# A change to a kernel

A Trainium2 kernel in Tile for eight cores. Each change is traced through the code before it is run; then its result is given, and at the end why.

## The inputs

From the reference program:

~~~python
kernel_name = 'mk_decoder_postln_d1_seqx_r4_689a29'
~~~

The reference program's inputs, by name, type and shape, before any split over the cores:

~~~text
x: bfloat16 [8, 256, 512]
fside_S2_0: bfloat16 [256]
ctx_2048: bfloat16 [8, 256, 512]
L0_attn_q1_w: bfloat16 [512, 512]
L0_attn_k1_w: bfloat16 [512, 512]
L0_attn_q2_w: bfloat16 [512, 512]
L0_attn_k2_w: bfloat16 [512, 512]
L0_attn_v_w: bfloat16 [512, 512]
L0_attn_o_w: bfloat16 [512, 512]
L0_attn_lambda_param: bfloat16 [16]
L0_xattn_k: bfloat16 [32, 512]
L0_ffn_w1: bfloat16 [1365, 512]
L0_ffn_w3: bfloat16 [1365, 512]
L0_ffn_w2: bfloat16 [512, 1365]
~~~

## The kernel

This version passes the check below.

~~~python
import math
import concourse.bass as bass
import concourse.tile as tile
from concourse import mybir
from concourse.libnrt import PhysicalAddress, get_dma_mask_from_physical, logical_to_physical_core_id
BF = mybir.dt.bfloat16
F32 = mybir.dt.float32
U16 = mybir.dt.uint16
ACT = mybir.ActivationFunctionType
ALU = mybir.AluOpType
AX = mybir.AxisListType
P = 128
GROUPS = [list(range(8))]
HID = 1365
CH = 126
NCH = 11
HS = 6 * CH
HP = NCH * CH
REST = HID - HS - 4 * CH
W1O, W3O = 0, HS
FF = 2 * HS + 16
MAGIC = 192.0
def input_shard_spec():
    ax = ("core_a", "core_b", "hbm")
    return {
        "x": (ax, None, None),
        "ctx_2048": (ax, None, None),
        "L0_ffn_w1": (None, ("core_a", "core_b")),
        "L0_ffn_w3": (None, ("core_a", "core_b")),
        "L0_ffn_w2": (ax, None),
    }
def kernel(tc, ins, outs):
    nc = tc.nc
    out = outs[0]
    x_d, ctx_d = ins["x"], ins["ctx_2048"]
    skip_d, lam_d, kc_d = ins["fside_S2_0"], ins["L0_attn_lambda_param"], ins["L0_xattn_k"]
    w1_d, w3_d, w2_d = ins["L0_ffn_w1"], ins["L0_ffn_w3"], ins["L0_ffn_w2"]
    WN = ["q1", "k1", "q2", "k2", "v", "o"]
    w_d = {n: ins["L0_attn_%s_w" % n] for n in WN}
    scale = 1.0 / math.sqrt(32.0)
    def rev(ap):
        st = [list(q) for q in ap.ap]
        return bass.AP(ap.tensor, ap.offset + (st[-1][1] - 1) * st[-1][0], st[:-1] + [[-st[-1][0], st[-1][1]]])
    import contextlib
    with contextlib.ExitStack() as es:
        cp = es.enter_context(tc.sbuf_pool(name="const", bufs=1))
        wk = es.enter_context(tc.sbuf_pool(name="work", bufs=2))
        b8 = es.enter_context(tc.sbuf_pool(name="big8", bufs=3))
        psM = es.enter_context(tc.psum_pool(name="psM", bufs=8))
        dp = es.enter_context(tc.tile_pool(name="dram", bufs=1, space=bass.MemoryType.DRAM))
        wz = cp.tile([P, 512], BF, name="wz")
        nc.vector.memset(wz[:], 0.0)
        ident = cp.tile([P, P], BF, name="ident")
        nc.gpsimd.affine_select(out=ident[:], in_=wz[:, 0:P], compare_op=ALU.not_equal, fill=1.0, base=0,
                                pattern=[[-1, P]], channel_multiplier=1)
        warm = psM.tile([P, 512], F32, name="psm")
        for i in range(6):
            nc.tensor.matmul(warm[:], lhsT=wz[:, 0:P], rhs=wz[:], start=True, stop=True)
        x_sb = cp.tile([P, 2, 512], BF, name="x_sb")
        nc.sync.dma_start(out=x_sb[:], in_=x_d[0].rearrange("(t p) d -> p t d", p=P))
        wn = {}
        for g in range(3):
            t = b8.tile([P, 2, 4, 512], BF, name="wn%d" % g, tag="big8")
            for j in range(2):
                wn[WN[2 * g + j]] = t[:, j]
        for lo, hi in ((0, 1), (1, 4)):
            for n in WN[:5]:
                nc.sync.dma_start(out=wn[n][:, lo:hi],
                                  in_=w_d[n][lo * P:hi * P, :].rearrange("(c p) d -> p c d", p=P))
        pid = nc.sync.partition_id()
        w13s = []
        half = pid % 2
        for w, nm in ((w1_d, "w1s"), (w3_d, "w3s")):
            t = cp.tile([CH, 6, P], BF, name=nm)
            nc.gpsimd.memset(t[96:CH, 4, :], 0.0)
            nc.gpsimd.memset(t[:, 5, :], 0.0)
            nc.sync.dma_start(
                out=t[:, 0:4, :], in_=w[bass.ds(half * HS, 4 * CH), :].rearrange("(c p) d -> p c d", p=CH)
            )
            nc.sync.dma_start(out=t[0:REST, 4, :], in_=w[bass.ds(half * HS + 4 * CH, REST), :])
            nc.sync.dma_start(out=t[REST:CH, 4, :], in_=w[4 * CH + REST:5 * CH, :], cond=half < 1)
            nc.sync.dma_start(out=t[:, 5, :], in_=w[5 * CH:HS, :], cond=half < 1)
            w13s.append(t)
        w1s, w3s = w13s
        w2s = cp.tile([64, HP], BF, name="w2s")
        nc.vector.memset(w2s[:, HID:HP], 0.0)
        nc.sync.dma_start(out=w2s[:, 0:HID], in_=w2_d[:, :])
        nc.sync.dma_start(out=wn["o"], in_=w_d["o"].rearrange("(c p) d -> p c d", p=P))
        ctx_sb = cp.tile([P, 2, 512], BF, name="ctx_sb")
        nc.sync.dma_start(out=ctx_sb[:], in_=ctx_d[0].rearrange("(t p) d -> p t d", p=P))
        skip_sb = cp.tile([P, 2], BF, name="skip_sb")
        with nc.allow_non_contiguous_dma(reason="256 values"):
            nc.sync.dma_start(out=skip_sb[:], in_=skip_d.rearrange("(t p) -> p t", p=P))
        lam_sb = cp.tile([P, 16], BF, name="lam_sb")
        nc.sync.dma_start(out=lam_sb[:], in_=bass.AP(lam_d, 0, [[0, P], [1, 16]]))
        ksb = cp.tile([32, 512], BF, name="ksb")
        nc.sync.dma_start(out=ksb[:], in_=kc_d[:, :])
        krev = cp.tile([32, 640], BF, name="krev")
        nc.gpsimd.memset(krev[:, 512:640], 0.0)
        nc.gpsimd.tensor_copy(out=krev[:, 0:512], in_=rev(ksb[:]))
        kpad = dp.tile([32, 640], BF, name="kpad")
        nc.sync.dma_start(out=kpad[:], in_=krev[:])
        G = cp.tile([P, 32, 512], BF, name="G")
        x1rep = cp.tile([P, 16, 512], BF, name="x1rep")
        def load_g(g):
            kp = kpad[:]
            nc.sync.dma_start(
                out=G[:, 8 * g:8 * g + 8, :],
                in_=bass.AP(kp.tensor, kp.offset + 8 * g * 640, [[1, P], [640, 8], [1, 512]]),
            )
        load_g(0)
        load_g(1)
        def load_rest():
            for h2 in range(2):
                for j in range(8):
                    nc.sync.dma_start(
                        out=x1rep[64 * h2 + 8 * j:64 * h2 + 8 * j + 8, :, :],
                        in_=bass.AP(ctx_d, 8 * h2 * 512, [[512, 8], [16 * 512, 16], [1, 512]]),
                    )
            load_g(2)
            load_g(3)
        ones = cp.tile([P, P], BF, name="ones")
        nc.vector.memset(ones[:], 1.0)
        onesf = cp.tile([P, P], F32, name="onesf")
        nc.vector.memset(onesf[:], 1.0)
        Bs = cp.tile([P, 16], BF, name="Bs")
        nc.gpsimd.affine_select(out=Bs[:], in_=ones[:, 0:16], compare_op=ALU.is_ge, fill=0.0, base=0,
                                pattern=[[-8, 16]], channel_multiplier=1)
        nc.gpsimd.affine_select(out=Bs[:], in_=Bs[:], compare_op=ALU.is_ge, fill=0.0, base=7,
                                pattern=[[8, 16]], channel_multiplier=-1)
        Sel = cp.tile([P, 2, 32], BF, name="Sel")
        nc.vector.memset(Sel[:], 0.0)
        for pp in range(2):
            nc.vector.tensor_copy(out=Sel[:, pp, 16 * pp:16 * pp + 16], in_=Bs[:])
        BD = cp.tile([P, 16, 8], BF, name="BD")
        nc.vector.tensor_copy(out=BD[:], in_=Bs[:].unsqueeze(2).to_broadcast([P, 16, 8]))
        mhalf = cp.tile([P, 1], F32, name="mhalf")
        nc.vector.memset(mhalf[:], -0.5)
        mmag = cp.tile([P, 1], F32, name="mmag")
        nc.vector.memset(mmag[:], -MAGIC)
        pmag = cp.tile([P, 1], F32, name="pmag")
        nc.vector.memset(pmag[:], MAGIC)
        pick = cp.tile([P, 2, P], BF, name="pick")
        gate = cp.tile([P, 1], F32, name="gate")
        pk = cp.tile([P, 2], F32, name="pk")
        nc.vector.tensor_reduce(out=pk[:], in_=ident[:].rearrange("p (i z) -> p z i", z=32)[:, 0:2, :], axis=AX.X,
                                op=ALU.add)
        nc.vector.tensor_copy(out=pick[:], in_=pk[:].unsqueeze(2).to_broadcast([P, 2, P]))
        negm = []
        for i in range(4):
            t = cp.tile([P, P], BF, name="negm%d" % i)
            nc.vector.memset(t[:], 0.0)
            negm.append(t)
        def tr(o, i):
            k = i.shape[0]
            nc.tensor.transpose(o, i, ident[:k, :k])
        xT = cp.tile([P, 4, 256], BF, name="xT")
        ps = psM.tile([P, 4, 256], BF, name="psm")
        for t in range(2):
            for c in range(4):
                tr(ps[:, c, t * P:(t + 1) * P], x_sb[:, t, c * P:(c + 1) * P])
        nc.vector.tensor_copy(out=xT[:], in_=ps[:])
        qk = {n: cp.tile([P, 4, 256], BF, name="p_" + n) for n in WN[:4]}
        va = cp.tile([P, 2, 16, 33], BF, name="va")
        nc.vector.memset(va[:, :, :, 32:33], 1.0)
        def proj_transpose(names, ec):
            k = len(names)
            w = wk.tile([P, 2, 4, P], BF, name="wTc", bufs=4)
            if ec == 0:
                for j, n in enumerate(names):
                    ps = psM.tile([P, 4, P], BF, name="psm")
                    for dc in range(4):
                        tr(ps[:, dc, :], wn[n][:, ec, dc * P:(dc + 1) * P])
                    if j:
                        nc.vector.tensor_copy(out=w[:, j], in_=ps[:])
                    else:
                        nc.scalar.copy(out=w[:, j], in_=ps[:])
                return w
            ps = psM.tile([P, 2, 4, P], BF, name="psm")
            for j, n in enumerate(names):
                for dc in range(4):
                    tr(ps[:, j, dc, :], wn[n][:, ec, dc * P:(dc + 1) * P])
            if ec < 2 and names[0] != "q2":
                nc.scalar.copy(out=w[:, 0:k], in_=ps[:, 0:k])
            else:
                nc.vector.tensor_copy(out=w[:, 0:k], in_=ps[:, 0:k])
            return w
        def proj_apply(names, ec, w):
            if names == ("v",):
                pp = psM.tile([P, 256], F32, name="psm")
                for t in range(2):
                    for dc in range(4):
                        nc.tensor.matmul(pp[:, t * P:(t + 1) * P], lhsT=xT[:, dc, t * P:(t + 1) * P],
                                         rhs=w[:, 0, dc, :], start=(dc == 0), stop=(dc == 3))
                nc.scalar.copy(out=va[:, :, 4 * ec:4 * ec + 4, 0:32],
                               in_=pp[:].rearrange("p (t h e) -> p t h e", t=2, h=4))
            else:
                if ec:
                    both = psM.tile([P, 2, 256], F32, name="psm")
                    pps = [both[:, j] for j in range(2)]
                else:
                    pps = [psM.tile([P, 256], F32, name="psm")[:] for j in range(2)]
                for j in range(2):
                    for dc in range(4):
                        nc.tensor.matmul(pps[j], lhsT=w[:, j, dc, :], rhs=xT[:, dc, :], start=(dc == 0), stop=(dc == 3))
                for j, n in enumerate(names):
                    if j and ec == 0:
                        nc.vector.tensor_copy(out=qk[n][:, ec, :], in_=pps[j])
                    else:
                        nc.scalar.copy(out=qk[n][:, ec, :], in_=pps[j])
        NAMES = {"a": ("q1", "k1"), "b": ("q2", "k2"), "v": ("v",)}
        held = {}
        def projections(seq):
            for op in seq.split():
                kind, m, ec = op[0], op[1], int(op[2])
                if kind == "T":
                    held[m, ec] = proj_transpose(NAMES[m], ec)
                else:
                    proj_apply(NAMES[m], ec, held.pop((m, ec)))
                yield
        wTo = cp.tile([P, 4, 512], BF, name="wTo")
        def transpose_o():
            for half in range(2):
                ps = psM.tile([P, 2, 512], BF, name="psm")
                for dd in range(2):
                    dc = half * 2 + dd
                    for ec in range(4):
                        tr(ps[:, dd, ec * P:(ec + 1) * P], wn["o"][:, ec, dc * P:(dc + 1) * P])
                nc.vector.tensor_copy(out=wTo[:, 2 * half:2 * half + 2, :], in_=ps[:])
                yield
        sums = cp.tile([P, 4], F32, name="sums")
        sc = cp.tile([P, 4], F32, name="sc")
        s23 = cp.tile([P, 1], F32, name="s23")
        own = cp.tile([P, FF], BF, name="own")
        own2 = cp.tile([P, NCH * 64], BF, name="own2")
        nc.gpsimd.memset(sums[:], 0.0)
        nc.gpsimd.memset(own2[96:P, :], 0.0)
        nc.gpsimd.memset(own[:, 2 * HS:FF], 0.0)
        fw = cp.tile([P, 8, FF], BF, name="fw")
        fw2 = cp.tile([P, 8, NCH * 64], BF, name="fw2")
        def ffn_weights():
            shards = ((w1s, CH, 6 * P), (w3s, CH, 6 * P), (w2s, 64, HP))
            def flat(i):
                return shards[i][0][:].rearrange("p c d -> p (c d)") if i < 2 else shards[i][0][:]
            def magnitudes(i):
                n, f = shards[i][1:]
                junk = wk.tile([P, NCH * P], BF, name="junk", tag="gT")
                nc.vector.tensor_scalar(out=junk[:n, :f].bitcast(U16), in0=flat(i).bitcast(U16), scalar1=0x7FFF,
                                        scalar2=None, op0=ALU.bitwise_and)
                return junk
            def add_up(i, junk):
                n, f = shards[i][1:]
                m = P if i < 2 else CH
                for c in range(f // m):
                    nc.tensor.matmul(pss[0:m, i:i + 1], lhsT=junk[:n, c * m:c * m + m], rhs=ones[:n, 0:1],
                                     start=(c == 0), stop=(c == f // m - 1))
            def transposed(i):
                t, n, m = ((w1s, 6, CH), (w3s, 6, CH), (w2s, NCH, 64))[i]
                ps = psM.tile([P, n, m], BF, name="psm")
                for c in range(n):
                    if i < 2:
                        tr(ps[:, c, :], t[:, c, :])
                    else:
                        tr(ps[0:CH, c, :], t[:, CH * c:CH * c + CH])
                return ps
            def collect(i, ps):
                n, o = ((P, own[:, 0:HS]), (P, own[:, HS:2 * HS]), (CH, own2[0:CH, :]))[i]
                nc.scalar.activation(out=o, in_=ps[0:n].rearrange("p a b -> p (a b)"), func=ACT.Identity,
                                     bias=mmag[0:n, :])
            def ternary(i):
                n = shards[i][1]
                v = flat(i)
                nc.vector.tensor_scalar(out=v, in0=v, scalar1=rsc[:n, i:i + 1], scalar2=MAGIC, op0=ALU.mult, op1=ALU.add)
                nc.vector.tensor_scalar(out=v, in0=v, scalar1=MAGIC - 1, scalar2=MAGIC + 1, op0=ALU.max, op1=ALU.min)
            s_own = cp.tile([1, 4], F32, name="s_own")
            s_all = cp.tile([1, 8, 4], F32, name="s_all")
            with tc.collective(replica_groups=GROUPS, shared_outs=[s_all[:]], sems=1, stream="s") as cc:
                j0 = magnitudes(0)
                yield
                pss = psM.tile([P, 4], F32, name="psm")
                add_up(0, j0)
                j1 = magnitudes(1)
                yield
                add_up(1, j1)
                j2 = magnitudes(2)
                yield
                add_up(2, j2)
                yield
                nc.vector.tensor_copy(out=sums[:, 0:2], in_=pss[:, 0:2])
                nc.vector.tensor_copy(out=sums[0:CH, 2:3], in_=pss[0:CH, 2:3])
                yield
                nc.tensor.matmul(pss[0:1, :], lhsT=onesf[:, 0:1], rhs=sums[:], start=True, stop=True)
                yield
                nc.vector.tensor_copy(out=s_own[:], in_=pss[0:1, :])
                inc = cc.remote_dma_broadcast_einops(s_all[:], s_own[:], remote_sem=cc.sems[0], repeat="R p f -> S p R f")
                cc.wait_inc(cc.sems[0], inc, acquire=[s_all[:]])
                nc.gpsimd.memset(G[:, 16:32:8, 0:1], 0.0)
                nc.gpsimd.memset(x1rep[:, 0, 0:1], 0.0)
                load_rest()
            yield
            with tc.collective(replica_groups=GROUPS, shared_outs=[fw[:], fw2[:]], sems=2, stream="w") as cc:
                s_red = cp.tile([1, 4], F32, name="s_red")
                nc.vector.tensor_reduce(out=s_red[:], in_=s_all[:].rearrange("p r f -> p f r"), axis=AX.X, op=ALU.add)
                yield
                psr = psM.tile([P, 4], F32, name="psm")
                nc.tensor.matmul(psr[:], lhsT=onesf[0:1, :], rhs=s_red[:], start=True, stop=True)
                yield
                nc.vector.tensor_scalar(out=sc[:], in0=psr[:], scalar1=1.0 / (HID * 512), scalar2=None, op0=ALU.mult)
                rsc = cp.tile([P, 4], F32, name="rsc")
                nc.vector.reciprocal(out=rsc[:, 0:3], in_=sc[:, 0:3])
                nc.vector.tensor_tensor(out=s23[:], in0=sc[:, 1:2], in1=sc[:, 2:3], op=ALU.mult)
                yield
                ternary(0)
                yield
                ternary(1)
                yield
                collect(0, transposed(0))
                yield
                collect(1, transposed(1))
                inc = cc.remote_dma_broadcast_einops(fw[:], own[:], remote_sem=cc.sems[0], repeat="R p f -> S p R f")
                cc.wait_inc(cc.sems[0], inc, acquire=[fw[:]])
                yield
                ternary(2)
                yield
                ps = transposed(2)
                yield
                collect(2, ps)
                inc = cc.remote_dma_broadcast_einops(fw2[:], own2[:], remote_sem=cc.sems[1], repeat="R p f -> S p R f")
                cc.wait_inc(cc.sems[1], inc, acquire=[fw2[:]])
            yield
        x2e = cp.tile([P, 2, 4, P, 8], BF, name="x2e")
        ctxs = cp.tile([P, 2, 512], BF, name="ctxs")
        cT = cp.tile([P, 2, 4, P], BF, name="cT")
        skf = cp.tile([P, 2], F32, name="skf")
        def ctx_layouts():
            ps = psM.tile([P, 2, 4, P], BF, name="psm")
            for t in range(2):
                for c in range(4):
                    tr(ps[:, t, c, :], ctx_sb[:, t, c * P:(c + 1) * P])
            nc.scalar.copy(out=cT[:], in_=ps[:])
            nc.vector.tensor_copy(out=skf[:], in_=skip_sb[:])
            for t in range(2):
                nc.vector.tensor_scalar(out=ctxs[:, t], in0=ctx_sb[:, t], scalar1=skf[:, t:t + 1], scalar2=None,
                                        op0=ALU.mult)
            for t in range(2):
                for c in range(4):
                    nc.gpsimd.tensor_copy(out=x2e[:, t, c], in_=cT[:, t, c].unsqueeze(2).to_broadcast([P, P, 8]))
                    yield
        class Norm:
            def __init__(self, *ys, act=False):
                self.ys, self.act = ys, act
                k = len(ys)
                self.st = wk.tile([P, k, 6], F32, name="st%d" % k)
                for i in range(k):
                    self.stats(i)
            def stats(self, i):
                nc.vector.bn_stats(out=self.st[:, i], in_=self.ys[i])
                if i < len(self.ys) - 1:
                    return
                self.mv = wk.tile([P, 2], F32, name="mv")
                nc.vector.bn_aggr(out=self.mv[:], in_=self.st[:].rearrange("p k s -> p (k s)"))
                ve = wk.tile([P, 1], F32, name="ve")
                nc.vector.tensor_scalar(out=ve[:], in0=self.mv[:, 1:2], scalar1=1e-5, scalar2=None, op0=ALU.add)
                self.rs = wk.tile([P, 1], F32, name="rs")
                nc.gpsimd.tensor_tensor(out=self.rs[:], in0=ve[:], in1=mhalf[:], op=ALU.pow)
                if self.act:
                    self.nb = wk.tile([P, 1], F32, name="nb")
                    nc.gpsimd.tensor_scalar(out=self.nb[:], in0=self.mv[:, 0:1], scalar1=self.rs[:], scalar2=-1.0,
                                            op0=ALU.mult, op1=ALU.mult)
            def on_dve(self, o, y):
                nc.vector.tensor_scalar(out=o, in0=y, scalar1=self.mv[:, 0:1], scalar2=self.rs[:], op0=ALU.subtract,
                                        op1=ALU.mult)
            def on_act(self, o, y):
                nc.scalar.activation(out=o, in_=y, func=ACT.Identity, scale=self.rs[:], bias=self.nb[:])
            def apply(self, o):
                self.on_act(o, self.ys[0])
        x1ns, x2ns, atts, zss, x2Ts, gTs, xvs, aTs, vTs, norms = ({} for _ in range(10))
        for t in range(2):
            atts[t] = wk.tile([P, 512], BF, name="att")
        class Pair:
            def __init__(self, k, ec, t, i0):
                self.k, self.ec, self.t, self.i0 = k, ec, t, i0
                self.tq = slice(t * P, (t + 1) * P)
            def scores(self, other):
                s1 = [psM.tile([P, 2, 256], F32, name="psm") for _ in range(2)]
                for a in range(2):
                    for i in range(2):
                        rg = slice(32 * (self.i0 + i), 32 * (self.i0 + i) + 32)
                        nc.tensor.matmul(s1[i][:, a, :], lhsT=qk["q%d" % (a + 1)][rg, self.ec, self.tq],
                                         rhs=qk["k%d" % (a + 1)][rg, self.ec, :], start=True, stop=True)
                        yield
                self.nm = negm[self.k % 4]
                for i in range(2):
                    if i and other:
                        other.combine()
                    c = 32 * (self.i0 + i)
                    nc.vector.tensor_reduce(out=self.nm[:, c:c + 2], in_=s1[i][:], axis=AX.X, op=ALU.max, negate=True)
            def maxes(self):
                pst = psM.tile([P, P], BF, name="psm")
                tr(pst[:], self.nm[:])
                self.nmT = wk.tile([P, P], BF, name="nmT", bufs=3)
                nc.scalar.copy(out=self.nmT[:], in_=pst[:])
            def probs(self):
                s2 = [psM.tile([P, 2, 2, P], F32, name="psm") for _ in range(2)]
                for a in range(2):
                    for kc in range(2):
                        for i in range(2):
                            rg = slice(32 * (self.i0 + i), 32 * (self.i0 + i) + 32)
                            nc.tensor.matmul(s2[i][:, a, kc, :],
                                             lhsT=qk["k%d" % (a + 1)][rg, self.ec, kc * P:(kc + 1) * P],
                                             rhs=qk["q%d" % (a + 1)][rg, self.ec, self.tq], start=True, stop=False)
                            if i:
                                yield
                        for i in range(2):
                            r = 32 * (self.i0 + i)
                            nc.tensor.matmul(s2[i][:, a, kc, :], lhsT=pick[r:r + 2, a, :],
                                             rhs=self.nmT[r:r + 2, :], start=False, stop=True)
                self.s2 = s2
            def exps(self, lo=0, hi=2):
                if lo == 0:
                    self.pT = wk.tile([P, 2, 2, 2, P], BF, name="pT", bufs=3)
                for i in range(lo, hi):
                    nc.scalar.activation(out=self.pT[:, i], in_=self.s2[i][:], func=ACT.Exp, scale=scale)
            def values(self, bank):
                av = bank[:, P:P + 132].rearrange("p (a i e) -> p a i e", a=2, i=2)
                h0 = 4 * self.ec + self.i0
                for i in range(2):
                    for a in range(2):
                        for kc in range(2):
                            nc.tensor.matmul(av[:, a, i, :], lhsT=self.pT[:, i, a, kc, :],
                                             rhs=va[:, kc, h0 + i, :], start=(kc == 0), stop=(kc == 1))
                rc = wk.tile([P, 2, 2], F32, name="rc")
                nc.vector.reciprocal(out=rc[:], in_=av[:, :, :, 32])
                self.av, self.rc, self.h0 = av, rc, h0
            def combine(self):
                av, rc, h0 = self.av, self.rc, self.h0
                tm = wk.tile([P, 2, 2, 32], F32, name="tm", bufs=3)
                nc.vector.tensor_tensor(out=tm[:], in0=av[:, :, :, 0:32],
                                        in1=rc[:].unsqueeze(3).to_broadcast([P, 2, 2, 32]), op=ALU.mult)
                nc.gpsimd.tensor_tensor(out=tm[:, 1], in0=tm[:, 1],
                                        in1=lam_sb[:, h0:h0 + 2].unsqueeze(2).to_broadcast([P, 2, 32]), op=ALU.mult)
                nc.gpsimd.tensor_tensor(out=atts[self.t][:, h0 * 32:h0 * 32 + 64].rearrange("p (i e) -> p i e", i=2),
                                        in0=tm[:, 0], in1=tm[:, 1], op=ALU.subtract)
        def out_transpose(t):
            pst = psM.tile([P, 4, P], BF, name="psm")
            for c in range(4):
                tr(pst[:, c, :], atts[t][:, c * P:(c + 1) * P])
            aTs[t] = wk.tile([P, 4, P], BF, name="aT")
            if t:
                nc.vector.tensor_copy(out=aTs[t][:], in_=pst[:])
            else:
                nc.scalar.copy(out=aTs[t][:], in_=pst[:])
        def out_project(t):
            po = psM.tile([P, 512], F32, name="psm")
            nc.tensor.matmul(po[:], lhsT=ident[:], rhs=x_sb[:, t], start=True, stop=False)
            for c in range(4):
                nc.tensor.matmul(po[:], lhsT=aTs[t][:, c, :], rhs=wTo[:, c, :], start=False, stop=(c == 3))
            norms[1, t] = lambda: Norm(po[:], act=True)
        def stats(i, t):
            norms[i, t] = norms[i, t]()
        def norm1(t):
            x1ns[t] = wk.tile([P, 512], BF, name="x1n")
            norms[1, t].apply(x1ns[t][:])
        def conv_transpose(t):
            x1n = x1ns[t]
            pst = psM.tile([P, 4, P], BF, name="psm")
            for c in range(4):
                tr(pst[:, c, :], x1n[:, c * P:(c + 1) * P])
            vTs[t] = wk.tile([P, 4, P], BF, name="vT", tag="aT")
            nc.scalar.copy(out=vTs[t][:], in_=pst[:])
        def conv_products(t):
            xvs[t] = wk.tile([P, 512], BF, name="xv")
            nc.vector.tensor_tensor(out=xvs[t][:], in0=x1ns[t][:], in1=ctxs[:, t], op=ALU.mult)
        def conv_outer(t, lo, hi):
            for c in range(lo, hi):
                kv = x2e[:, t, c].rearrange("p (h j) i -> p h j i", h=16)
                nc.vector.tensor_tensor(
                    out=kv, in0=kv,
                    in1=vTs[t][:, c].rearrange("p (h i) -> p h i", h=16).unsqueeze(2).to_broadcast([P, 16, 8, 8]),
                    op=ALU.mult)
        def conv_skip(t):
            pc = psM.tile([P, 512], F32, name="psm")
            nc.tensor.matmul(pc[:], lhsT=BD[:].rearrange("p a b -> p (a b)"), rhs=xvs[t][:], start=True, stop=True)
            zss[t] = wk.tile([P, 512], BF, name="zs")
            nc.vector.tensor_tensor(out=zss[t][:], in0=pc[:], in1=ctx_sb[:, t], op=ALU.mult)
        def conv_group(t, pps):
            ycs = [psM.tile([P, 512], F32, name="psm") for _ in pps]
            for mc in range(4):
                for yc, pp in zip(ycs, pps):
                    for h2 in range(2):
                        hl = 2 * pp + h2
                        nc.tensor.matmul(yc[64 * h2:64 * h2 + 64, 0:512 - mc * P],
                                         lhsT=x2e[:, t, mc, 8 * hl:8 * hl + 8, :].rearrange("p j i -> p (j i)"),
                                         rhs=G[:, 16 * t + hl, mc * P:512], start=(mc == 0), stop=(mc == 3))
                yield
            for yc, pp in zip(ycs, pps):
                conv_gate(t, pp, yc)
        def conv_gate(t, pp, yc):
            ys = wk.tile([P, 512], BF, name="ys", bufs=3)
            nc.scalar.copy(out=ys[:], in_=rev(yc[:]))
            xr = x1rep[:, 8 * t + pp]
            nc.vector.tensor_tensor(out=xr, in0=ys[:], in1=xr, op=ALU.mult)
        def conv_part(t, p2):
            for pp in (2 * p2, 2 * p2 + 1):
                for _ in conv_group(t, (pp,)):
                    pass
        def conv_sum(t):
            pz = psM.tile([P, 512], F32, name="psm")
            nc.tensor.matmul(pz[:], lhsT=ident[:], rhs=zss[t][:], start=True, stop=False)
            nc.tensor.matmul(pz[:], lhsT=ident[:], rhs=x1ns[t][:], start=False, stop=False)
            for pp in range(8):
                if pp == 4:
                    yield
                q = 32 * (pp % 4)
                pq = 2 * (pp % 4) + pp // 4
                nc.tensor.matmul(pz[q:q + 32, :], lhsT=Sel[:, pp // 4, :], rhs=x1rep[:, 8 * t + pq], start=False,
                                 stop=(pp >= 4))
            norms[2, t] = lambda: Norm(pz[:], act=(t == 0))
        def norm2(t):
            x2ns[t] = wk.tile([P, 512], BF, name="x2n")
            (norms[2, t].on_dve if t else norms[2, t].on_act)(x2ns[t][:], norms[2, t].ys[0])
        def ffn_pre(t):
            x2n = x2ns[t]
            pst = psM.tile([P, 4, P], BF, name="psm")
            for c in range(4):
                tr(pst[:, c, :], x2n[:, c * P:(c + 1) * P])
            x2Ts[t] = wk.tile([P, 4, P], BF, name="x2T", tag="aT")
            if t:
                nc.vector.tensor_copy(out=x2Ts[t][:], in_=pst[:])
            else:
                nc.scalar.copy(out=x2Ts[t][:], in_=pst[:])
            gTs[t] = wk.tile([P, NCH, P], BF, name="gT", tag="gT")
        def ffn_part(t, j0):
            n = min(4, NCH - j0)
            hh = [psM.tile([P, 4, P], F32, name="psm") for _ in range(2)]
            for u, off in enumerate((W1O, W3O)):
                for j in range(n):
                    for c in range(4):
                        o = off + CH * ((j0 + j) % 6)
                        nc.tensor.matmul(hh[u][:, j, :], lhsT=fw[:, 2 * c + (j0 + j) // 6, o:o + P],
                                         rhs=x2Ts[t][:, c, :], start=(c == 0), stop=(c == 3))
            sg = wk.tile([P, 4, P], BF, name="sg")
            nc.scalar.activation(out=sg[:, 0:n], in_=hh[0][:, 0:n], func=ACT.Silu, scale=sc[:, 0:1])
            nc.vector.scalar_tensor_tensor(out=gTs[t][:, j0:j0 + n], in0=hh[1][:, 0:n], scalar=s23[:], in1=sg[:, 0:n],
                                           op0=ALU.mult, op1=ALU.mult)
        def ffn_sum(t):
            parts = 1 + t
            n = 512 // parts
            pfs = []
            for i in range(parts):
                pf = psM.tile([P, n], F32, name="psm")
                nc.tensor.matmul(pf[:], lhsT=ident[:], rhs=x2ns[t][:, n * i:n * i + n], start=True, stop=False)
                for j in range(NCH):
                    nc.tensor.matmul(pf[:], lhsT=gTs[t][0:CH, j, :],
                                     rhs=fw2[0:CH, (n // 64) * i:(n // 64) * (i + 1), 64 * j:64 * j + 64],
                                     start=False, stop=(j == NCH - 1))
                pfs.append(pf[:])
            norms[3, t] = lambda: Norm(*pfs, act=True)
        def finish(t):
            fin = wk.tile([P, 512], BF, name="fin")
            norms[3, t].apply(fin[:])
            allo = b8.tile([P, 8, 512], BF, name="allo", tag="big8")
            with tc.collective(replica_groups=GROUPS, shared_outs=[allo[:]], sems=1, stream="o%d" % t) as cc:
                inc = cc.remote_dma_broadcast_einops(allo[:], fin[:], remote_sem=cc.sems[0], repeat="R p f -> S p R f")
                cc.wait_inc(cc.sems[0], inc, acquire=[allo[:]])
            nc.sync.dma_start(out=out[:, t * P:(t + 1) * P, :].rearrange("r p l -> p r l"), in_=allo[:])
        def exit_to_rank0(t):
            fin = wk.tile([P, 512], BF, name="fin")
            norm = norms[3, t]
            norm.on_dve(fin[:, 0:256], norm.ys[0])
            norm.on_act(fin[:, 256:512], norm.ys[1])
            nc.sync.dma_start(out=out[0, t * P:(t + 1) * P, :], in_=fin[:], cond=pid < 1)
            allo = b8.tile([P, 8, 512], BF, name="allo", tag="big8")
            with tc.collective(replica_groups=GROUPS, shared_outs=[allo[:]], sems=1, stream="o%d" % t) as cc:
                sem = cc.sems[0]
                for arm in tc.SwitchCoreId([mybir.EngineType.Pool]):
                    rank = arm.logical % 8
                    chip = arm.logical - rank
                    node = arm.node_id_4
                    to = logical_to_physical_core_id(chip, node)
                    pa = PhysicalAddress.from_phys(to, node_id=node)
                    if rank:
                        cc.remote_dma(allo[:, rank], fin[:], remote_sem=sem, pid=pa.pnc, routing_id=pa.rid,
                                      dma_engine_mask=get_dma_mask_from_physical(int(arm) % 128, to))
                    else:
                        cc.wait_entry_barrier(synchronizes=[allo[:]])
                        total = sum(get_dma_mask_from_physical(logical_to_physical_core_id(chip + r, node), to).bit_count()
                                    for r in range(1, 8))
                        cc.wait_inc(sem, total, acquire=[allo[:]])
            nc.sync.dma_start(out=out[1:8, t * P:(t + 1) * P, :].rearrange("r p l -> p r l"), in_=allo[:, 1:8],
                              cond=pid < 1)
        order = [(0, 0), (0, 1), (1, 0), (2, 0), (3, 0), (1, 1), (2, 1), (3, 1)]
        units = [Pair(k, *order[k // 2], 2 * (k % 2)) for k in range(16)]
        stream = projections("Ta0 Tb0 Tv0 Pa0 Pb0 Pv0 Ta1 Tb1 Tv1 Pa1 Pb1 Pv1 Ta2 Tb2 Tv2 Pa2 Pb2 Pv2 Ta3 Tb3 Tv3 Pa3 Pb3 Pv3")
        W, C, O = ffn_weights(), ctx_layouts(), transpose_o()
        def warm(n):
            ps = psM.tile([P, 512], F32, name="psm")
            for _ in range(n):
                nc.tensor.matmul(ps[:], lhsT=wz[:, 0:P], rhs=wz[:], start=True, stop=True)
        def call(f, *a):
            f(*a)
            yield
        p = stream
        c_ = call
        steps = {
            1: [p] * 2, 2: [p] * 2 + [W], 3: [p] * 2 + [W], 4: [p] * 3 + [W, C], 5: [p] * 3 + [W, C, C],
            6: [p] * 2 + [W, C, C], 7: [p] * 3 + [W, C, C], 8: [p] * 2 + [W, C, O], 9: [C, O],
            15: [c_(out_transpose, 0)],
        }
        post = {
            9: [W], 10: [W], 11: [W], 12: [W], 13: [W, W], 14: [W], 15: [c_(out_project, 0), c_(stats, 1, 0)],
        }
        warmers = {9: 3, 10: 5, 11: 5, 12: 6, 13: 6, 14: 6, 15: 4}
        def attend(k, dummies=0):
            bank = psM.tile([P, 512], F32, name="psm")
            for _ in range(dummies):
                nc.tensor.matmul(bank[:, 260:512], lhsT=wz[:, 0:P], rhs=wz[:, 0:252], start=True, stop=True)
            units[k].values(bank)
        def drain(g):
            for _ in g:
                pass
        engines = {mybir.EngineType.PE, mybir.EngineType.Activation, mybir.EngineType.DVE, mybir.EngineType.Pool}
        with tc.manual_schedule(engines=engines):
            for _ in range(5):
                next(stream)
            n = len(units)
            for k in range(n):
                if 5 <= k:
                    attend(k - 5, warmers.get(k, 0))
                for g in steps.get(k, []):
                    next(g, None)
                if 2 <= k:
                    units[k - 2].maxes()
                todo = []
                if 3 <= k:
                    todo.append(units[k - 3].probs())
                todo.append(units[k].scores(units[k - 5] if k >= 5 else None))
                while todo:
                    for g in list(todo):
                        if next(g, "end") == "end":
                            todo.remove(g)
                if 3 <= k:
                    units[k - 3].exps()
                for g in post.get(k, []):
                    next(g, None)
            units[14].maxes()
            drain(units[13].probs())
            units[13].exps()
            attend(11, 3)
            units[11].combine()
            units[15].maxes()
            drain(units[14].probs())
            norm1(0)
            attend(12, 3)
            units[12].combine()
            units[14].exps(0, 1)
            warm(2)
            conv_transpose(0)
            conv_outer(0, 0, 1)
            drain(units[15].probs())
            attend(13, 4)
            units[13].combine()
            units[14].exps(1, 2)
            units[15].exps()
            conv_outer(0, 1, 3)
            part = conv_group(0, range(4))
            next(part)
            attend(14)
            units[14].combine()
            attend(15)
            units[15].combine()
            conv_outer(0, 3, 4)
            conv_products(0)
            nc.scalar.activation(out=gate[:], in_=mhalf[:], func=ACT.Silu)
            for _ in range(3):
                next(part)
            out_transpose(1)
            conv_skip(0)
            drain(part)
            part = conv_group(0, (4, 5))
            for _ in range(4):
                next(part)
            out_project(1)
            stats(1, 1)
            drain(part)
            conv_part(0, 3)
            norm1(1)
            next(W)
            drain(conv_sum(0))
            stats(2, 0)
            conv_transpose(1)
            next(W)
            conv_outer(1, 0, 4)
            for g in (W, C, O):
                drain(g)
            norm2(0)
            part = conv_group(1, range(4))
            for _ in range(2):
                next(part)
            ffn_pre(0)
            conv_products(1)
            for _ in range(2):
                next(part)
            drain(part)
            conv_part(1, 2)
            conv_skip(1)
            conv_part(1, 3)
            ffn_part(0, 0)
            drain(conv_sum(1))
            stats(2, 1)
            ffn_part(0, 4)
            norm2(1)
            ffn_part(0, 8)
            ffn_sum(0)
            ffn_pre(1)
            stats(3, 0)
            finish(0)
            warm(2)
            ffn_part(1, 0)
            ffn_part(1, 4)
            ffn_part(1, 8)
            ffn_sum(1)
            stats(3, 1)
        exit_to_rank0(1)
~~~

## The check

Each version is built for the chip and then run in the instruction-level simulator with its race detector on. The run must end, and the outputs must be finite and agree with the reference within bounds. A version can fail by a data race, a semaphore race, a deadlock, NaN or inf, wrong values, a read of memory that it has not written, or a refusal by the build. The simulator fills memory that was never written with NaN and refuses most reads of bytes that still belong to an earlier tile. Tile gives a tile its slot at its first write; tiles of one tag take their slots in the order in which the code first writes them, while other ready work may be reordered; a deadlock over slots is found when the kernel is built. The race detector takes semaphore waits and drains, with what follows from them, as order. Queue order serves between TensorE's matmuls and transposes, except in the row-tile case below; on another engine it does not order a compute instruction's write after an earlier compute instruction's read, whatever the distance. It also counts as data races, when nothing orders them, two engines on one PSUM bank and 32-partition quadrant, reads included; two matmuls from different row tiles of one tiling mode into one bank and quadrant; and two Pool instructions in which different Q7 cores both read or both write the same 16 partitions, the cores being counted from each operand's start partition. A wait on an engine's compute instruction covers its earlier compute instructions. Most reads of SBUF or PSUM bytes last written under another tensor's name are refused, padding included.

## Change 1, to the kernel above

~~~diff
--- before.py
+++ after.py
@@ -381,7 +381,7 @@
             def __init__(self, k, ec, t, i0):
                 self.k, self.ec, self.t, self.i0 = k, ec, t, i0
                 self.tq = slice(t * P, (t + 1) * P)
-            def scores(self, other):
+            def scores(self):
                 s1 = [psM.tile([P, 2, 256], F32, name="psm") for _ in range(2)]
                 for a in range(2):
                     for i in range(2):
@@ -391,8 +391,6 @@
                         yield
                 self.nm = negm[self.k % 4]
                 for i in range(2):
-                    if i and other:
-                        other.combine()
                     c = 32 * (self.i0 + i)
                     nc.vector.tensor_reduce(out=self.nm[:, c:c + 2], in_=s1[i][:], axis=AX.X, op=ALU.max, negate=True)
             def maxes(self):
@@ -605,10 +603,10 @@
         steps = {
             1: [p] * 2, 2: [p] * 2 + [W], 3: [p] * 2 + [W], 4: [p] * 3 + [W, C], 5: [p] * 3 + [W, C, C],
             6: [p] * 2 + [W, C, C], 7: [p] * 3 + [W, C, C], 8: [p] * 2 + [W, C, O], 9: [C, O],
-            15: [c_(out_transpose, 0)],
+            13: [c_(out_transpose, 0)], 15: [c_(conv_transpose, 0)],
         }
         post = {
-            9: [W], 10: [W], 11: [W], 12: [W], 13: [W, W], 14: [W], 15: [c_(out_project, 0), c_(stats, 1, 0)],
+            9: [W], 10: [W], 11: [W], 12: [W], 13: [W, W, c_(out_project, 0), c_(stats, 1, 0)], 14: [W, c_(norm1, 0)],
         }
         warmers = {9: 3, 10: 5, 11: 5, 12: 6, 13: 6, 14: 6, 15: 4}
         def attend(k, dummies=0):
@@ -625,42 +623,32 @@
                 next(stream)
             n = len(units)
             for k in range(n):
-                if 5 <= k:
-                    attend(k - 5, warmers.get(k, 0))
-                for g in steps.get(k, []):
-                    next(g, None)
+                todo = []
                 if 2 <= k:
-                    units[k - 2].maxes()
-                todo = []
-                if 3 <= k:
-                    todo.append(units[k - 3].probs())
-                todo.append(units[k].scores(units[k - 5] if k >= 5 else None))
+                    todo.append(units[k - 2].probs())
+                todo.append(units[k].scores())
                 while todo:
                     for g in list(todo):
                         if next(g, "end") == "end":
                             todo.remove(g)
+                if 2 <= k:
+                    units[k - 2].exps()
                 if 3 <= k:
-                    units[k - 3].exps()
+                    attend(k - 3, warmers.get(k, 0))
+                    units[k - 3].combine()
+                for g in steps.get(k, []):
+                    next(g, None)
+                if 1 <= k:
+                    units[k - 1].maxes()
                 for g in post.get(k, []):
                     next(g, None)
-            units[14].maxes()
-            drain(units[13].probs())
-            units[13].exps()
-            attend(11, 3)
-            units[11].combine()
+            drain(units[14].probs())
+            units[14].exps()
+            attend(13)
+            units[13].combine()
+            conv_outer(0, 0, 1)
             units[15].maxes()
-            drain(units[14].probs())
-            norm1(0)
-            attend(12, 3)
-            units[12].combine()
-            units[14].exps(0, 1)
-            warm(2)
-            conv_transpose(0)
-            conv_outer(0, 0, 1)
             drain(units[15].probs())
-            attend(13, 4)
-            units[13].combine()
-            units[14].exps(1, 2)
             units[15].exps()
             conv_outer(0, 1, 3)
             part = conv_group(0, range(4))
~~~

### Trace

1. The hunks in order.
 - `scores(self, other)` becomes `scores(self)`, and the inner `other.combine()` goes; this concerns the `s1` banks, `negm` and `tm`.
 - `steps`: `out_transpose(0)` moves from 15 to 13, and `conv_transpose(0)` enters at 15 (tag `aT`, `psm`).
 - `post`: `out_project(0)` and `stats(1, 0)` move from 15 to 13, and `norm1(0)` enters at 14 (`po`, `x1n`).
 - Loop body: probs(k-2) and scores(k) now come first, then exps(k-2), attend(k-3), combine(k-3), `steps[k]`, maxes(k-1) and `post[k]`.
 - Tail: shortened to units 13, 14 and 15; `norm1(0)`, `conv_transpose(0)` and `warm(2)` are dropped there.

2. Does each unit still run every stage once, in order?
 - Unit 0: scores at k=0, maxes at k=1, probs and exps at k=2, attend and combine at k=3.
 - Unit 7: scores 7, maxes 8, probs 9, attend 10.
 - Unit 12: scores 12, maxes 13, probs and exps 14, attend 15.
 - Unit 13: probs and exps at 15, attend in the tail.
 - Unit 14: maxes at 15, then probs, exps and attend in the tail.
 - Unit 15: all after scores in the tail.
 Nothing is skipped or doubled. Closed by `if 1 <= k: units[k - 1].maxes()` and the tail lines.

3. Are `negm`, `nmT` and `pT` deep enough? `negm[self.k % 4]` written at k is read at k+1, before its reuse at k+4. `nmT` has bufs=3: maxes(k-1) is written when nmT of k-2 was already read by probs in the same iteration. `pT` has bufs=3: exps(k-2) precedes attend(k-3), so two are live; in the tail units 13 and 14, then 14 and 15. Three slots cover it.

4. Can the eight `psm` slots jam at build? At k=14 the live tiles are two `s2`, two `s1`, and `po` of `out_project(0)` from post 13 until `norm1(0)` in post 14. That is five. `s1` ends at the two reduces and `s2` at `exps`, before `attend` takes its bank; `combine` now directly follows and frees it. In k=15, `conv_transpose(0)` adds one transient tile, after `po` is dead. For k=3 to 8, `pss` and short projection tiles lie beside the four score tiles, which are dead before `steps`. The tail's `conv_group(0, range(4))` takes four while banks of units 14 and 15 come and go. The count stays under eight; no cycle of slots appears.

5. Is `atts[0]` complete for `out_transpose(0)` at k=13? The order puts t=0 at units 0, 1, 4, 5, 6, 7, 8, 9 (entry 1 is (0, 1), units 2 and 3). Unit 9 combines at k=12. `steps[13]` follows, and `wTo` was finished by `O` at steps 8 and 9. Closed by `units[k - 3].combine()` at k=12.

6. Do the moved norm and convolution steps see their data? `stats(1, 0)` is in post 13, `norm1(0)` in post 14 writes `x1n`, and `steps[15]` transposes it into `vT`. Tag `aT`, bufs=2: `aTs[0]` is finally read by `out_project(0)` at 13, so `out_transpose(1)` in the tail finds a slot. `conv_outer(0, 0, 1)` needs `x2e[:, 0, 0]`, whose writer is in `C`, advanced from k=4 on. All closed.

7. Are the projections issued before the scores that read them? Formerly `steps[k]` stood ahead of `scores`; now it stands behind. Five `next(stream)` calls first perform Ta0 Tb0 Tv0 Pa0 Pb0. Then `steps` performs:
 - k=1: Pv0 Ta1
 - k=2: Tb1 Tv1
 - k=3: Pa1 Pb1
 - k=4: Pv1 Ta2 Tb2
 - k=5: Tv2 Pa2 Pb2
 - k=6: Pv2 Ta3
 - k=7: Tb3 Tv3 Pa3
 - k=8: Pb3 Pv3
 That is 19, all 24 with the first five.
 Unit 0 (ec 0) has Pa0 and Pb0. Unit 4 (ec 1, scores at k=4) has Pa1 and Pb1 from k=3. Unit 6 (ec 2) has Pa2 and Pb2 from k=5.
 Unit 8 is `order[4]` = (3, 0), ec 3. At k=8 its scores run with only Pa3 done. For a=0, `qk["q1"][rg, 3, ...]` and `qk["k1"]` are written. For a=1, `lhsT=qk["q2"][rg, 3, 0:128]` and `rhs=qk["k2"][rg, 3, :]` read bytes whose only writer is Pb3, `nc.scalar.copy(out=qk[n][:, ec, :], in_=pps[j])`, called in `steps[8]` after those matmuls.

8. Could dependency tracking or reordering save this read? `tc.manual_schedule(engines=engines)` includes PE and Activation, and the read precedes the write in the trace, so the later copy is a write after a read. Tile tracks dependencies from access history; it makes the copy follow the matmuls, not the reverse. Does another writer touch ec 3 of `p_q2` or `p_k2`? No memset exists on `qk`; Pb0, Pb1 and Pb2 write ec 0 to 2 only. The tiles are from `const`, bufs=1, each under its own name, so no earlier tile supplied these bytes. They hold the simulator's NaN fill.

9. Remaining places, briefly. `va`: unit 8 attends at k=11 and Pv3 is at k=8. Unit 9's scores at k=9 follow Pb3. The `W` calls keep their iterations and number. The dropped `warm(2)` carried no data.

10. Forecast. The build has no slot cycle or illegal operand from the change, so the run reaches k=8. There the a=1 score matmuls of unit 8 read the ec=3 blocks of `p_q2` and `p_k2` before Pb3 writes them, on every schedule and on every core. NaN would follow downstream, through the maxima and exponentials, but the first event is the read of unwritten memory. No data race or semaphore fault was found ahead of it.

Verdict before the run: it reads memory that it has not written, or goes out of bounds (chance of passing: 3 in 100).

### Result

The version read memory that it had not written, or went out of bounds.

~~~text
concourse.bass_interp.WorkerFailure: Worker process crashed during simulation: 1 (exit code 1), 2 (exit code 1), 3 (exit code 1), 4 (exit code 1), 5 (exit code 1), 6 (exit code 1), 7 (exit code 1), 8 (exit code 1)
Worker 1 raised RuntimeError: Attempt to read data for sbuf tensor p_q2_218 (id: 40) accessed memory that's uninitialized
(The other workers' errors are in this exception's `raised`, and on stderr.)
~~~

## Trying a fix

Step 7 found this fault, and step 8 shows why nothing rescues it: the message's `p_q2_218` is the tile `p_q2`, whose ec 3 block unit 8 reads at k=8. A repair must issue Pb3 by `steps[7]`; moving one projection step there keeps the new loop order.

~~~diff
--- before.py
+++ after.py
@@ -603,5 +603,5 @@
         steps = {
             1: [p] * 2, 2: [p] * 2 + [W], 3: [p] * 2 + [W], 4: [p] * 3 + [W, C], 5: [p] * 3 + [W, C, C],
-            6: [p] * 2 + [W, C, C], 7: [p] * 3 + [W, C, C], 8: [p] * 2 + [W, C, O], 9: [C, O],
+            6: [p] * 2 + [W, C, C], 7: [p] * 4 + [W, C, C], 8: [p] + [W, C, O], 9: [C, O],
             13: [c_(out_transpose, 0)], 15: [c_(conv_transpose, 0)],
         }
~~~

Iteration 7 now issues Tb3, Tv3, Pa3 and Pb3, so both halves of unit 8's scores follow their writers; Pv3 stays at 8, before unit 8 attends at 11. The total remains 24. The extra product bank at 7 is short-lived beside `pss`, and at most three `wTc` tiles are held of four. A slot jam or a race in the reordered tail that the crash hid is the remaining risk, and looks small. Chance of passing: 86 in 100.

The patched version passed the check.

The pass confirms that the build accepts the slots and that the write of q2 and k2 at ec 3 precedes unit 8's scores; it was not run on a chip. The patch cures the fault, adds no wait beyond that order and gives up no part of the change. "A repair must issue Pb3 by `steps[7]`" is too strict: `post[7]`, or the step calls placed before the scores at k=8, also precede the read.

## Why change 1 failed

The rule, that unwritten bytes may as a rule not be read, comes from the check. Before the change the call in `steps[8]` was early enough, because the loop ran `steps[k]` ahead of the scores of the same iteration. By the code a chip would be harmed too: unit 8 would use stale bytes for q2 and k2 (not run).

The trace in hindsight. The forecast was right. Step 7 decided it, by counting the stream against `order`, and step 8 closed the other writers. Step 4's span of "k=3 to 8" for `pss` holds: it is first made by the second `next(W)`, in `steps[3]`, and last read by the seventh, in `steps[8]`, through `nc.vector.tensor_copy(out=s_own[:], in_=pss[0:1, :])`; the W call in post 9 does not touch it. The first result shows that the build accepted the slots of the failing version; the pass of the patched version shows it with `Pb3` at k=7, and bears out that the reordered loop and tail hid no second fault that the check finds.

To carry over. When a software-pipelined loop moves its scores ahead of the step that advances a projection generator, count the generator's calls up to each iteration and check that the block the scores read is already written.
